# A change to a kernel

A Trainium2 kernel in Tile for eight cores. Each change is traced through the code before it is run; then its result is given, and at the end why.

## The inputs

From the reference program:

~~~python
kernel_name = 'mk_adj_ffn_d1_adj_r2_6eced2'
~~~

The reference program's inputs, by name, type and shape, before any split over the cores:

~~~text
x: bfloat16 [2048, 512]
adj: bfloat16 [2048, 2048]
L0_ffn_shared_w1: bfloat16 [1024, 512]
L0_ffn_shared_w2: bfloat16 [512, 1024]
L0_ffn_expert_w1: bfloat16 [8, 1024, 512]
L0_ffn_expert_w2: bfloat16 [8, 512, 1024]
L0_ffn_router_w: bfloat16 [8, 512]
L0_ffn_ln_gamma: bfloat16 [512]
L0_ffn_ln_beta: bfloat16 [512]
~~~

## The kernel

This version passes the check below.

~~~python
import numpy as np
import concourse.bass as bass
from concourse import mybir
from concourse.libnrt import CoreAddress, get_dma_mask_from_physical, logical_to_physical_core_id
AF = mybir.ActivationFunctionType
ALU = mybir.AluOpType
AX = mybir.AxisListType
BF = mybir.dt.bfloat16
F16 = mybir.dt.float16
F32 = mybir.dt.float32
I32 = mybir.dt.int32
G = [list(range(8))]
EPS = 1e-5
CAP = 64
SYNC = mybir.DependencyInfo(mybir.DependencyClass.Sync, mybir.DependencyReason.DATA)
def input_shard_spec():
    c8 = ("core_a", "core_b", "hbm")
    return {
        "x": (c8, None),
        "L0_ffn_shared_w1": (c8, None),
        "L0_ffn_shared_w2": (c8, None),
        "L0_ffn_expert_w1": (c8, None, None),
        "L0_ffn_expert_w2": (c8, None, None),
    }
def kernel(tc, ins, outs):
    nc = tc.nc
    E = mybir.EngineType
    with tc.sbuf_pool(name="sb", bufs=1) as sb, tc.psum_pool(name="ps", bufs=2) as ps:
        with tc.manual_schedule(engines={E.PE, E.Activation, E.DVE}):
            _body(tc, ins, outs, sb, ps)
SHARE = {"Hsx": "vd", "Hxx": "x1T", "ysx": "scr", "yrx": "q2", "PTx": "ub", "GPx": "xh", "Px": "xs"}
def _body(tc, ins, outs, sb, ps):
    nc = tc.nc
    E = mybir.EngineType
    x, adj, out = ins["x"], ins["adj"], outs[0]
    sw1, sw2 = ins["L0_ffn_shared_w1"], ins["L0_ffn_shared_w2"]
    ew1, ew2 = ins["L0_ffn_expert_w1"], ins["L0_ffn_expert_w2"]
    rw, gam, bet = ins["L0_ffn_router_w"], ins["L0_ffn_ln_gamma"], ins["L0_ffn_ln_beta"]
    v, s, g, pe = nc.vector, nc.scalar, nc.gpsimd, nc.tensor
    def T(shape, dt, name, tag=None, bufs=1):
        tag = tag or SHARE.get(name, name)
        return sb.tile(shape, dt, name=name, tag=tag, bufs=bufs)
    pid = nc.sync.partition_id()
    arow = T([128, 2, 2048], BF, "arow", "r1")
    acol = T([128, 16, 256], BF, "acol", "r0")
    xs = T([128, 2, 512], BF, "xs")
    gb = T([8, 128], BF, "gb")
    rwt = T([8, 512], BF, "rwt")
    slot = T([128, 512], F16, "slot")
    w1 = T([128, 8, 512], BF, "w1")
    w2 = T([128, 4, 1024], BF, "w2")
    s1 = T([128, 512], BF, "s1")
    s2 = T([64, 1024], BF, "s2")
    nc.scalar.dma_start(out=xs[:], in_=x[:, :].rearrange("(t p) d -> p t d", p=128))
    for t in range(2):
        nc.sync.dma_start(out=arow[:, t, :], in_=adj[bass.ds(pid * 256 + t * 128, 128), :])
    for h in range(2):
        nc.sync.dma_start(out=acol[:, 8 * h:8 * h + 8, :],
                          in_=adj[1024 * h:1024 * h + 1024, bass.ds(pid * 256, 256)].rearrange("(k p) c -> p k c", p=128))
    ones = T([128, 128], BF, "ones")
    v.memset(ones[:], 1.0)
    mhalf = T([128, 8], F32, "mhalf")
    v.memset(mhalf[:], -0.5)
    euler = T([128, 16], F32, "euler")
    g.memset(euler[:], float(np.e))
    warm_a = T([128, 1], F32, "warm_a")
    s.activation(warm_a[:], mhalf[:, 0:1], AF.Silu)
    wsrc = T([128, 512], BF, "wsrc")
    g.memset(wsrc[:], 0.0)
    ident = T([128, 128], BF, "ident")
    g.affine_select(out=ident[:], in_=ones[:], pattern=[[-1, 128]], compare_op=ALU.is_equal, fill=0.0, base=0, channel_multiplier=1)
    def warm(n, tag="w"):
        pw_ = ps.tile([128, 512], F32, name="pw_", tag=tag)
        for _ in range(n):
            pe.matmul(pw_[:], lhsT=wsrc[:, 0:128], rhs=wsrc[:], start=True, stop=True)
    st = T([128, 2, 6], F32, "st")
    mv = T([128, 2, 2], F32, "mv")
    for t in range(2):
        v.bn_stats(st[:, t, :], xs[:, t, :])
        v.bn_aggr(mv[:, t, :], st[:, t, :])
    ve = T([128, 2], F32, "ve")
    v.tensor_scalar(ve[:], mv[:, :, 1], EPS, None, ALU.add)
    rstd = T([128, 2], F32, "rstd")
    g.tensor_tensor(rstd[:], ve[:], mhalf[:, 0:2], ALU.pow)
    xh = T([128, 2, 512], BF, "xh")
    for t in range(2):
        v.tensor_scalar(xh[:, t, :], xs[:, t, :], mv[:, t, 0:1], rstd[:, t:t + 1], ALU.subtract, ALU.mult)
    V = T([128, 2, 8, 512], BF, "V", "big0")
    dK = T([128, 8, 2], F32, "dK")
    rsum = T([128, 2], F32, "rsum")
    dinv = T([128, 2], F32, "dinv")
    AT = T([128, 16, 256], BF, "AT")
    S = T([128, 16, 256], BF, "S")
    scr = T([128, 2048], BF, "scr")
    with tc.collective(replica_groups=G, shared_outs=[V[:], dK[:]], sems=3) as cl:
        def send_v(t):
            return cl.remote_dma_broadcast_einops(V[:, t], xh[:, t, :], remote_sem=cl.sems[t], repeat="R p f -> S p R f")
        incs = [send_v(0)]
        s.activation(scr[:], arow[:, 0, :], AF.Copy, accum_out=rsum[:, 0:1])
        scr3 = T([128, 2048], BF, "scr3", "q2")
        v.tensor_scalar(scr3[:], arow[:, 1, :], 1.0, 2.0, ALU.mult, ALU.add, accum_out=rsum[:, 1:2])
        pdeg = ps.tile([128, 2], F32, name="pdeg", tag="tp")
        def at_group(q):
            pt = ps.tile([128, 4, 256], BF, name="pt", tag="f1")
            for kk in range(4):
                k = q * 4 + kk
                for t in range(2):
                    pe.transpose(pt[:, kk, t * 128:(t + 1) * 128], arow[:, t, k * 128:(k + 1) * 128], ident[:])
            s.activation(AT[:, q * 4:q * 4 + 4, :], pt[:], AF.Copy)
        def sadd(q):
            v.tensor_tensor(S[:, q * 4:q * 4 + 4, :], AT[:, q * 4:q * 4 + 4, :], acol[:, q * 4:q * 4 + 4, :], ALU.add)
        def cdeg(ks):
            for t in range(2):
                for k in ks:
                    pe.matmul(pdeg[:, t:t + 1], lhsT=acol[:, k, t * 128:(t + 1) * 128], rhs=ones[:, 0:1], start=(t == 0 and k == 0), stop=(t == 1 and k == 15))
        warm(8)
        for q in range(3):
            at_group(q)
        cdeg(range(8))
        at_group(3)
        cdeg(range(8, 16))
        v.tensor_scalar(rsum[:, 0:1], rsum[:, 0:1], 2.0, None, ALU.add)
        sadd(0)
        sadd(1)
        dmx = T([128, 2], F32, "dmx")
        for t in range(2):
            v.tensor_scalar(dmx[:, t:t + 1], pdeg[:, t:t + 1], rsum[:, t:t + 1], 1e-30, ALU.add, ALU.max)
        dpw = T([128, 2], F32, "dpw")
        g.tensor_tensor(dpw[:], dmx[:], mhalf[:, 0:2], ALU.pow)
        deg2 = T([128, 2], F32, "deg2")
        v.tensor_tensor(deg2[:], pdeg[:], rsum[:], ALU.add)
        pos = T([128, 2], F32, "pos")
        v.tensor_scalar(pos[:], deg2[:], 0.0, float(np.sqrt(2.0)), ALU.is_gt, ALU.mult)
        dlast = v.tensor_tensor(dinv[:], dpw[:], pos[:], ALU.mult)
        incd = cl.remote_dma_broadcast_einops(dK[:], dinv[:], remote_sem=cl.sems[2], repeat="R p f -> S p R f")
        incs.append(send_v(1))
        cl.wait_inc(cl.sems[0], incs[0], acquire=[V[:, 0]])
        cl.wait_inc(cl.sems[2], incd, acquire=[dK[:]])
        cl.wait_inc(cl.sems[1], incs[1], acquire=[V[:, 1]])
    late = [
        nc.sync.dma_start(out=gb[0:4, :], in_=gam[:].rearrange("(a d) -> a d", a=4)),
        nc.sync.dma_start(out=gb[4:8, :], in_=bet[:].rearrange("(a d) -> a d", a=4)),
        nc.sync.dma_start(out=rwt[:], in_=rw[:, :]),
        nc.sync.dma_start(out=s1[:], in_=sw1[:, :]),
        nc.sync.dma_start(out=s2[:], in_=sw2[:, :]),
        nc.sync.dma_start(out=w1[:], in_=ew1[0, :, :].rearrange("(a p) d -> p a d", p=128)),
    ]
    for d in late:
        tc.add_manual_dep(d.ins, dlast.ins.name, SYNC, reason="behind the degree factors")
    sadd(2)
    sadd(3)
    hd = T([128, 2], F32, "hd")
    v.tensor_scalar(hd[:], dinv[:], 0.5, None, ALU.mult)
    d2 = T([128, 2], F32, "d2")
    v.tensor_tensor(d2[:], dinv[:], dinv[:], ALU.mult)
    vd = T([128, 2, 512], F32, "vd")
    for t in range(2):
        s.activation(vd[:, t, :], xh[:, t, :], AF.Identity, scale=d2[:, t:t + 1])
    tri = T([128, 128], BF, "tri")
    identf = T([128, 128], F32, "identf")
    rev = T([128, 8], F32, "rev")
    seg = T([1, 8], BF, "seg")
    consts = [
        g.affine_select(out=tri[:], in_=ones[:], pattern=[[1, 128]], compare_op=ALU.is_ge, fill=0.0, base=0, channel_multiplier=-1),
        g.tensor_copy(identf[:], ident[:]),
        g.iota(out=rev[:], pattern=[[-1, 8]], base=8, channel_multiplier=0, allow_small_or_imprecise_dtypes=True),
        g.iota(out=seg[:], pattern=[[256, 8]], base=0, channel_multiplier=0, allow_small_or_imprecise_dtypes=True),
        g.iota(out=slot[:], pattern=[[256, 8], [1, CAP]], base=1, channel_multiplier=0, allow_small_or_imprecise_dtypes=True),
    ]
    for c in consts:
        tc.add_manual_dep(c.ins, dlast.ins.name, SYNC, reason="behind the degree factors")
    pg = ps.tile([128, 40], BF, name="pg", tag="tp")
    gbf = T([128, 8], F32, "gbf")
    wrT = T([128, 4, 8], F32, "wrT")
    gW = T([128, 4, 16], F32, "gW")
    gs = T([128, 16], F32, "gs")
    gsum = T([128, 16], F32, "gsum")
    gsp = T([128, 2, 16], BF, "gsp")
    def rconst():
        pe.transpose(pg[:, 0:8], gb[:], ident[0:8, 0:8])
        for b in range(4):
            pe.transpose(pg[:, 8 + 8 * b:16 + 8 * b], rwt[:, b * 128:(b + 1) * 128], ident[0:8, 0:8])
    def rconst1():
        v.tensor_copy(gbf[:], pg[:, 0:8])
        v.tensor_copy(wrT[:], pg[:, 8:40].rearrange("p (b e) -> p b e", b=4))
        for h in range(2):
            v.tensor_tensor(gW[:, :, 8 * h:8 * h + 8], wrT[:], gbf[:, 4 * h:4 * h + 4].unsqueeze(2).to_broadcast([128, 4, 8]), ALU.mult)
        v.tensor_reduce(gsum[:], gW[:].rearrange("p b e -> p e b"), AX.X, ALU.add)
        v.tensor_copy(gsp[:, 0, :], gsum[:])
        v.tensor_tensor(gsp[:, 1, :], gsum[:], gsp[:, 0, :], ALU.subtract)
    def rconst2():
        pb = ps.tile([128, 16], F32, name="pb", tag="tp")
        for i in range(2):
            pe.matmul(pb[:], lhsT=ones[:], rhs=gsp[:, i, :], start=(i == 0), stop=(i == 1))
        s.activation(gs[:], pb[:], AF.Copy)
    asum = T([128, 12], F32, "asum")
    sc_w1 = T([128, 3, 8], F32, "sc_w1")
    sc_w2 = T([128, 3, 4], F32, "sc_w2")
    scr2 = T([128, 1024], BF, "scr2", "scr")
    def scales(dst, src, n, c=slice(None)):
        v.tensor_scalar(dst[:, 0, c], src, 1.0 / n, 1e-5, ALU.mult, ALU.max)
        v.tensor_scalar(dst[:, 1, c], dst[:, 0, c], 0.5, None, ALU.mult)
        v.tensor_scalar(dst[:, 2, c], dst[:, 0, c], -0.5, None, ALU.mult)
    def vabs(w, a, n, col):
        v.tensor_reduce(asum[:, col:col + 1], w[:, a, :], AX.X, ALU.add, apply_absolute_value=True)
    def quant(w, aa, n, sc, engs, scaled=False):
        quant_sub(w, aa, quant_cmp(w, aa, n, sc, scaled), engs)
    def quant_cmp(w, aa, n, sc, scaled=False):
        gl = []
        for a in aa:
            gt = T([128, n], BF, "gt", f"gt{n}", bufs=3 if n == 512 else 2)
            lt = T([128, n], BF, "lt", f"lt{n}", bufs=3 if n == 512 else 2)
            k, o = (sc[:, 0, a:a + 1], ALU.mult) if scaled else (None, ALU.bypass)
            v.tensor_scalar(gt[:], w[:, a, :], sc[:, 1, a:a + 1], k, ALU.is_gt, o)
            v.tensor_scalar(lt[:], w[:, a, :], sc[:, 2, a:a + 1], k, ALU.is_lt, o)
            gl.append((gt, lt))
        return gl
    def quant_sub(w, aa, gl, engs):
        for a, (gt, lt), eng in zip(aa, gl, engs):
            last = eng.tensor_tensor(w[:, a, :], gt[:], lt[:], ALU.subtract)
        return last
    W1T = T([128, 4, 1024], BF, "W1T", "r0")
    W2T = T([128, 8, 512], BF, "W2T", "r1")
    def w1tp(b):
        pq = ps.tile([128, 1024], BF, name="pq", tag="w")
        for a in range(8):
            pe.transpose(pq[:, a * 128:(a + 1) * 128], w1[:, a, b * 128:(b + 1) * 128], ident[:])
        return pq
    def w1tc(b, pq, eng):
        if eng is s:
            s.activation(W1T[:, b, :], pq[:], AF.Copy)
        else:
            eng.tensor_copy(W1T[:, b, :], pq[:])
    def w1t(b, eng):
        w1tc(b, w1tp(b), eng)
    def w2t(j, eng):
        pq = ps.tile([128, 8, 128], BF, name="pq", tag="w")
        for f in range(8):
            pe.transpose(pq[:, f, :], w2[:, j, f * 128:(f + 1) * 128], ident[:])
        o_ = W2T[:, :, j * 128:(j + 1) * 128]
        if eng is s:
            s.activation(o_, pq[:], AF.Copy)
        else:
            v.tensor_copy(o_, pq[:])
    ub = T([128, 2, 512], BF, "ub")
    U = T([128, 2, 8, 512], BF, "U", "big1")
    SW = T([128, 8, 1024], BF, "SW")
    sws = T([128, 1024], BF, "sws")
    ssum = T([128, 2], F32, "ssum")
    v.memset(ssum[:], 0.0)
    warm(7)
    korder = [2 * r + t for t in range(2) for r in range(8)]
    def sscl(ks):
        for k in ks:
            v.tensor_scalar(S[:, k, :], S[:, k, :], dK[:, k // 2, k % 2:k % 2 + 1], None, ALU.mult)
    def sscale(nm, src, n):
        sc = T([128, 4, 1], F32, nm)
        v.tensor_scalar(sc[:, 0, :], src, 1.0 / n, 1e-5, ALU.mult, ALU.max)
        v.tensor_scalar(sc[:, 1, :], sc[:, 0, :], -1.0, None, ALU.mult)
        v.tensor_scalar(sc[:, 2, :], sc[:, 0, :], 0.5, None, ALU.mult)
        v.tensor_scalar(sc[:, 3, :], sc[:, 0, :], -0.5, None, ALU.mult)
        return sc
    def squant(dst, src, sc, n):
        v.tensor_scalar(dst[:n, 0], src, sc[:n, 2, 0:1], sc[:n, 0, 0:1], ALU.is_gt, ALU.mult)
        v.tensor_scalar(dst[:n, 1], src, sc[:n, 3, 0:1], sc[:n, 1, 0:1], ALU.is_lt, ALU.mult)
    def tquant(dst_ps, q, c0, n=128):
        pe.matmul(dst_ps, lhsT=q[:n, 0, c0:c0 + 128], rhs=ident[:n, :n], start=True, stop=False)
        pe.matmul(dst_ps, lhsT=q[:n, 1, c0:c0 + 128], rhs=ident[:n, :n], start=False, stop=True)
    q1 = T([128, 2, 512], BF, "q1")
    q2 = T([128, 2, 1024], BF, "q2")
    pu = [ps.tile([128, 512], F32, name="pu", tag="acc") for _ in range(2)]
    def umm(m, ii):
        for i in ii:
            k = korder[i]
            pe.matmul(pu[m][:], lhsT=S[:, k, m * 128:(m + 1) * 128], rhs=V[:, i // 8, k // 2, :], start=(i == 0), stop=(i == 15))
    sscl(korder[0:16])
    s.activation(scr2[:, 0:512], s1[:], AF.Abs, accum_out=ssum[:, 0:1])
    s.activation(scr2[0:64, :], s2[:], AF.Abs, accum_out=ssum[0:64, 1:2])
    umm(0, range(8))
    umm(1, range(3))
    umm(0, range(8, 16))
    rconst()
    umm(1, range(3, 16))
    squant(q1, s1[:], sscale("sc_s1", ssum[:, 0:1], 512), 128)
    for c in (slice(0, 256), slice(256, 512)):
        lu = v.scalar_tensor_tensor(ub[:, 0, c], pu[0][:, c], hd[:, 0:1], vd[:, 0, c], ALU.mult, ALU.add)
    rconst1()
    pq = ps.tile([128, 512], F32, name="pqs", tag="tp")
    for b in range(4):
        tquant(pq[:, b * 128:(b + 1) * 128], q1, b * 128)
    lu = v.scalar_tensor_tensor(ub[:, 1, :], pu[1][:], hd[:, 1:2], vd[:, 1, :], ALU.mult, ALU.add)
    for ld in (nc.sync.dma_start(out=w2[:, 0:2, :], in_=ew2[0, 0:256, :].rearrange("(a p) f -> p a f", p=128)),
               nc.sync.dma_start(out=w2[:, 2:4, :], in_=ew2[0, 256:512, :].rearrange("(a p) f -> p a f", p=128))):
        tc.add_manual_dep(ld.ins, lu.ins.name, SYNC, reason="behind u")
    for a in range(8):
        s.activation(scr2[:, 0:512], w1[:, a, :], AF.Abs, accum_out=asum[:, a:a + 1])
    s.activation(sws[:, 0:512], pq[:], AF.Copy)
    def w2abs(a):
        s.activation(scr2[:], w2[:, a, :], AF.Abs, accum_out=asum[:, 8 + a:9 + a])
    squant(q2, s2[:], sscale("sc_s2", ssum[:, 1:2], 1024), 64)
    scales(sc_w1, asum[:, 0:8], 512)
    quant(w1, [0, 1], 512, sc_w1, [v, g])
    pz = [ps.tile([128, 512], F32, name="pz", tag="acc") for _ in range(2)]
    def zmm(t, m, rs, c=slice(0, 512)):
        for r in rs:
            pe.matmul(pz[m][:, c], lhsT=AT[:, 2 * r + t, m * 128:(m + 1) * 128], rhs=U[:, t, r, c],
                      start=(t == 0 and r == 0 and c.start == 0), stop=(t == 1 and r == 7))
    def share2():
        pq = ps.tile([128, 512], F32, name="pqs", tag="w")
        for b in range(8):
            tquant(pq[:, b * 64:(b + 1) * 64], q2, b * 128, 64)
        s.activation(sws[:, 512:1024], pq[:], AF.Copy)
    with tc.collective(replica_groups=G, shared_outs=[U[:], SW[:]], sems=4) as cl:
        parts = [(U[:, 0, :, 0:256], ub[:, 0, 0:256]), (U[:, 0, :, 256:512], ub[:, 0, 256:512]), (U[:, 1], ub[:, 1, :]), (SW[:], sws[:])]
        def bcast(n):
            return cl.remote_dma_broadcast_einops(*parts[n], remote_sem=cl.sems[n], repeat="R p f -> S p R f")
        incs = [bcast(n) for n in range(3)]
        for n in range(3):
            cl.wait_inc(cl.sems[n], incs[n], acquire=[parts[n][0]])
        zmm(0, 0, range(8), slice(0, 256))
        zmm(0, 0, range(8), slice(256, 512))
        rconst2()
        share2()
        cl.wait_inc(cl.sems[3], bcast(3), acquire=[SW[:]])
    quant(w1, [2, 3], 512, sc_w1, [v, g])
    quant(w1, [4, 5], 512, sc_w1, [g, g])
    quant(w1, [6], 512, sc_w1, [g])
    x1 = T([128, 2, 512], F32, "x1")
    x1T = T([128, 4, 256], F32, "x1T")
    xnb = T([128, 2, 512], BF, "xnb")
    st2 = T([128, 2, 6], F32, "st2")
    mv2 = T([128, 2, 2], F32, "mv2")
    rr = T([128, 2, 4], F32, "rr")
    zmm(0, 1, range(8))
    w2abs(0)
    w2abs(1)
    zmm(1, 0, range(8))
    px = [ps.tile([128, 4, 128], F32, name="px", tag="tp") for _ in range(2)]
    pl = ps.tile([128, 2, 8], F32, name="pl", tag="tp")
    cl_ = T([128, 2, 8], F32, "cl_")
    lg = T([128, 2, 8], F32, "lg")
    hT = T([128, 4, 256], BF, "hT")
    base = T([128, 2, 2, 256], F32, "base")
    hs = T([128, 8, 256], BF, "hs")
    def xpose(m):
        for b in range(4):
            pe.transpose(px[m][:, b, :], x1[:, m, b * 128:(b + 1) * 128], identf[:])
    def xcopy(m):
        s.activation(x1T[:, :, m * 128:(m + 1) * 128], px[m][:], AF.Copy)
    def stats(m):
        v.bn_stats(st2[:, m, :], x1[:, m, :])
        v.bn_aggr(mv2[:, m, :], st2[:, m, :])
        v.tensor_scalar(rr[:, m, 0:1], mv2[:, m, 1:2], 1.0 + EPS, EPS * EPS, ALU.mult, ALU.add)
        p_ = g.tensor_tensor(rr[:, m, 1:2], rr[:, m, 0:1], mhalf[:, 0:1], ALU.pow)
        v.tensor_scalar(rr[:, m, 3:4], mv2[:, m, 0:1], -1.0, None, ALU.mult)
        return p_
    def norm(m):
        v.tensor_tensor(rr[:, m, 2:3], rr[:, m, 3:4], rr[:, m, 1:2], ALU.mult)
        v.scalar_tensor_tensor(cl_[:, m, :], gs[:, 0:8], rr[:, m, 2:3], gs[:, 8:16], ALU.mult, ALU.add)
        v.tensor_scalar(xnb[:, m, :], x1[:, m, :], mv2[:, m, 0:1], rr[:, m, 1:2], ALU.subtract, ALU.mult)
    def plmm(m):
        for b in range(4):
            pe.matmul(pl[:, m, :], lhsT=x1T[:, b, m * 128:(m + 1) * 128], rhs=gW[:, b, 0:8], start=(b == 0), stop=(b == 3))
    def lgop(m):
        v.scalar_tensor_tensor(lg[:, m, :], pl[:, m, :], rr[:, m, 1:2], cl_[:, m, :], ALU.mult, ALU.add)
    v.tensor_tensor(x1[:, 0, :], pz[0][:], xs[:, 0, :], ALU.add)
    zmm(1, 1, range(0, 4))
    xpose(0)
    xcopy(0)
    stats(0)
    quant(w1, [7], 512, sc_w1, [g])
    w2abs(2)
    w2abs(3)
    zmm(1, 1, range(4, 8))
    v.tensor_tensor(x1[:, 1, :], pz[1][:], xs[:, 1, :], ALU.add)
    lp = stats(1)
    plmm(0)
    xpose(1)
    xcopy(1)
    w1t(0, s)
    w1t(1, s)
    plmm(1)
    norm(0)
    norm(1)
    lgop(0)
    lgop(1)
    pt = ps.tile([128, 4, 256], BF, name="pth", tag="tp")
    for b in range(4):
        for t in range(2):
            pe.transpose(pt[:, b, t * 128:(t + 1) * 128], xnb[:, t, b * 128:(b + 1) * 128], ident[:])
    for b in range(4):
        s.activation(hT[:, b, :], pt[:, b, :], AF.Identity, scale=gbf[:, b:b + 1], bias=gbf[:, 4 + b:5 + b])
    def shared1(fs):
        for f in fs:
            p1 = ps.tile([128, 256], F32, name="p1", tag="f1")
            for b in range(4):
                pe.matmul(p1[:], lhsT=SW[:, f, b * 128:(b + 1) * 128], rhs=hT[:, b, :], start=(b == 0), stop=(b == 3))
            s.activation(hs[:, f, :], p1[:], AF.Silu)
    def shared2(h):
        p2 = ps.tile([128, 2, 256], F32, name="p2s", tag="tp")
        for t in range(2):
            for f in range(8):
                pe.matmul(p2[:, t].rearrange("p (r d) -> p r d", r=4), lhsT=hs[:, f, t * 128:(t + 1) * 128],
                          rhs=SW[:, 4 * h:4 * h + 4, 512 + f * 64:512 + f * 64 + 64], start=(f == 0), stop=(f == 7))
        v.tensor_tensor(base[:, h], p2[:], x1[:, :, h * 256:(h + 1) * 256], ALU.add)
    mx = T([128, 2], F32, "mx")
    v.tensor_reduce(mx[:], lg[:], AX.X, ALU.max)
    cand = T([128, 2, 8], F32, "cand")
    for t in range(2):
        v.scalar_tensor_tensor(cand[:, t, :], lg[:, t, :], mx[:, t:t + 1], rev[:, 0:8], ALU.is_ge, ALU.mult)
    cm = T([128, 2], F32, "cm")
    v.tensor_reduce(cm[:], cand[:], AX.X, ALU.max)
    M = T([128, 2, 8], BF, "M")
    v.tensor_tensor(M[:], cand[:], cm[:].unsqueeze(2).to_broadcast([128, 2, 8]), ALU.is_equal)
    pq2 = w1tp(2)
    pq3 = w1tp(3)
    pc = ps.tile([128, 24], F32, name="pc", tag="tp")
    pe.matmul(pc[:, 0:8], lhsT=tri[:], rhs=M[:, 0, :], start=True, stop=False)
    pe.matmul(pc[:, 0:8], lhsT=ones[0:1, :], rhs=seg[:], start=False, stop=True)
    pe.matmul(pc[:, 8:16], lhsT=tri[:], rhs=M[:, 1, :], start=True, stop=False)
    pe.matmul(pc[:, 8:16], lhsT=ones[:], rhs=M[:, 0, :], start=False, stop=False)
    pe.matmul(pc[:, 8:16], lhsT=ones[0:1, :], rhs=seg[:], start=False, stop=True)
    pe.matmul(pc[:, 16:24], lhsT=ones[:], rhs=M[:, 0, :], start=True, stop=False)
    pe.matmul(pc[:, 16:24], lhsT=ones[:], rhs=M[:, 1, :], start=False, stop=True)
    pcs = T([128, 24], F32, "pcs")
    lmax = T([128, 1], F32, "lmax")
    def place(rnd, nm):
        P = T([128, 2, 512], BF, f"P{nm}")
        mc = T([128, 2, 8], F32, f"mc{nm}")
        col = T([128, 2], F32, f"col{nm}")
        src = pcs if rnd else pc
        v.scalar_tensor_tensor(mc[:].rearrange("p t e -> p (t e)"), src[:, 0:16], -float(CAP * rnd), M[:].rearrange("p t e -> p (t e)"), ALU.add, ALU.mult)
        v.tensor_reduce(col[:], mc[:], AX.X, ALU.add)
        for t in range(2):
            v.tensor_scalar(P[:, t, :], slot[:], col[:, t:t + 1], None, ALU.is_equal)
        return P
    def dispatch(P, nm):
        Hs = T([128, 8, 258], BF, f"Hs{nm}")
        Hx = T([128, 8, 258], BF, f"Hx{nm}")
        v.tensor_copy(Hs[:, :, 256:258], lmax[:].unsqueeze(2).to_broadcast([128, 8, 2]))
        for b in range(4):
            pd = ps.tile([128, 512], F32, name="pd", tag="acc" if b < 2 else "tp")
            for t in range(2):
                pe.matmul(pd[:], lhsT=xnb[:, t, b * 128:(b + 1) * 128], rhs=P[:, t, :], start=(t == 0), stop=(t == 1))
            o_ = Hs[:, :, b * 64:(b + 1) * 64]
            i_ = pd[:].rearrange("p (e c) -> p e c", e=8)
            if b % 2 == 0:
                v.tensor_scalar(o_, i_, gbf[:, b:b + 1], gbf[:, 4 + b:5 + b], ALU.mult, ALU.add)
            else:
                s.activation(o_, i_, AF.Identity, scale=gbf[:, b:b + 1], bias=gbf[:, 4 + b:5 + b])
        with tc.collective(replica_groups=G, shared_outs=[Hx[:]], sems=1) as cl:
            inc = cl.remote_dma_broadcast_einops(Hx[:], Hs[:], remote_sem=cl.sems[0], rearrange="R p S f -> S p R f")
            cl.wait_inc(cl.sems[0], inc, acquire=[Hx[:]])
        return Hx
    P0 = place(0, "a")
    dl = T([128, 2, 8], F32, "dl")
    ex = T([128, 2, 8], F32, "ex")
    es = T([128, 2], F32, "es")
    gate = T([128, 2], F32, "gate")
    v.tensor_copy(pcs[:], pc[:])
    v.tensor_reduce(lmax[:], pcs[:, 16:24], AX.X, ALU.max)
    w1tc(2, pq2, s)
    w1tc(3, pq3, v)
    shared1([0])
    v.tensor_tensor(dl[:], lg[:], mx[:].unsqueeze(2).to_broadcast([128, 2, 8]), ALU.subtract)
    g.tensor_tensor(ex[:].rearrange("p t e -> p (t e)"), euler[:], dl[:].rearrange("p t e -> p (t e)"), ALU.pow)
    Hx0 = dispatch(P0, "a")
    scales(sc_w2, asum[:, 8:12], 1024)
    shared1([1, 2, 3])
    gl0 = quant_cmp(w2, [0], 1024, sc_w2, True)
    gl1 = quant_cmp(w2, [1], 1024, sc_w2, True)
    quant_sub(w2, [1], gl1, [g])
    quant_sub(w2, [0], gl0, [v])
    shared1([4, 5])
    quant(w2, [2], 1024, sc_w2, [v], True)
    w2t(0, s)
    shared1([6, 7])
    quant(w2, [3], 1024, sc_w2, [v], True)
    w2t(1, s)
    w2t(2, v)
    gm = T([1, 1], F32, "gm")
    gi = T([1, 1], I32, "gi")
    v.tensor_reduce(gm[:], Hx0[0:1, :, 256], AX.X, ALU.max)
    v.tensor_copy(gi[:], gm[:])
    v.tensor_reduce(es[:], ex[:], AX.X, ALU.add)
    v.reciprocal(gate[:], es[:])
    shared2(0)
    w2t(3, v)
    def experts(Hx, P, nm, first=False):
        h1 = T([128, 8, 4, 128], BF, "h1")
        for f in range(8):
            p1 = ps.tile([128, 512], F32, name="p1", tag="f1")
            for b in range(4):
                pe.matmul(p1[:].rearrange("p (r c) -> p r c", r=8), lhsT=W1T[:, b, f * 128:(f + 1) * 128],
                          rhs=Hx[:, :, b * 64:(b + 1) * 64], start=(b == 0), stop=(b == 3))
            s.activation(h1[:, f].rearrange("p q (r i) -> p r q i", r=8),
                         p1[:].rearrange("p (r q i) -> p r q i", r=8, q=4), AF.Silu, scale=sc_w1[:, 0, f:f + 1])
        PT = T([128, 4, 256], BF, f"PT{nm}")
        GP = T([128, 2, 512], BF, f"GP{nm}")
        for t in range(2):
            v.tensor_scalar(GP[:, t, :].rearrange("p (q r i) -> p r q i", q=4, r=8),
                            P[:, t, :].rearrange("p (r q i) -> p r q i", r=8, q=4), gate[:, t:t + 1], None, ALU.mult)
        pt = ps.tile([128, 4, 256], BF, name="ptq", tag="tp")
        for q in range(4):
            for t in range(2):
                pe.transpose(pt[:, q, t * 128:(t + 1) * 128], GP[:, t, q * 128:(q + 1) * 128], ident[:])
        v.tensor_copy(PT[:], pt[:])
        ys = T([128, 2, 4, 256], BF, f"ys{nm}")
        yr = T([128, 2, 4, 256], BF, f"yr{nm}")
        with tc.collective(replica_groups=G, shared_outs=[yr[:]] + ([FO[:]] if first else []), sems=9 if first else 4) as cl:
            incs = []
            def pair(h, j):
                for i in range(2):
                    p2 = ps.tile([128, 256], F32, name="p2", tag="f1" if i else "acc")
                    for f in range(8):
                        pe.matmul(p2[:], lhsT=h1[:, f, 2 * j + i, :], rhs=W2T[:, f, h * 256:(h + 1) * 256], start=(f == 0), stop=(f == 7))
                    if i:
                        s.activation(ys[:, h, 2 * j + i, :], p2[:], AF.Copy)
                    else:
                        v.tensor_copy(ys[:, h, 2 * j + i, :], p2[:])
                incs.append(cl.remote_dma_broadcast_einops(yr[:, h, 2 * j:2 * j + 2, :], ys[:, h, 2 * j:2 * j + 2, :], remote_sem=cl.sems[2 * h + j],
                                                           rearrange="R (S i) q f -> S (R i) q f"))
            def arrive(i):
                cl.wait_inc(cl.sems[i], incs[i], acquire=[yr[:, i // 2, 2 * (i % 2):2 * (i % 2) + 2, :]])
            pair(0, 0)
            pair(0, 1)
            pair(1, 0)
            arrive(0)
            arrive(1)
            if first:
                rows(yr, PT, 0, slice(0, 1))
                send(cl, 4, [0], [0])
            pair(1, 1)
            if first:
                rows(yr, PT, 0, slice(1, 2))
                send(cl, 4, [1], [1])
            arrive(2)
            arrive(3)
            if first:
                shared2(1)
                rows(yr, PT, 1, slice(0, 1))
                rows(yr, PT, 1, slice(1, 2))
                send(cl, 4, [2, 3], [2, 3])
        return yr, PT
    def combine(yr, PT, h, ts=slice(0, 2)):
        po = ps.tile([128, 2, 256], F32, name="po", tag="w")
        for t in range(2)[ts]:
            for q in range(4):
                pe.matmul(po[:, t, :], lhsT=PT[:, q, t * 128:(t + 1) * 128], rhs=yr[:, h, q, :], start=(q == 0), stop=(q == 3))
        return po[:, ts]
    ov = out[:, :].rearrange("(r t p) (h d) -> h p r t d", p=128, t=2, h=2)
    fin = T([128, 2, 2, 256], BF, "fin")
    FO = T([128, 2, 8, 2, 256], BF, "FO", "big0")
    pieces = [(h, slice(t, t + 1)) for h in range(2) for t in range(2)]
    def rows(yr, PT, h, ts):
        v.tensor_tensor(fin[:, h, ts], combine(yr, PT, h, ts), base[:, h, ts], ALU.add)
    def send(cl, sem0, now, collect=()):
        for arm in tc.SwitchCoreId([E.Pool, E.SP]):
            me = arm.logical % 8
            node = arm.logical % 128
            root = logical_to_physical_core_id(node - me, arm.node_id_4)
            dst = CoreAddress.from_physical(root)
            if me:
                mask = get_dma_mask_from_physical(arm.pa.phys, root)
                for n in now:
                    h, ts = pieces[n]
                    cl.remote_dma(FO[:, h, me, ts, :], fin[:, h, ts], remote_sem=cl.sems[sem0 + n], pid=dst.pnc, routing_id=dst.rid,
                                  dma_engine_mask=mask, local_sem=cl.sems[sem0 + 4])
                if 3 in now:
                    cl.wait_inc(cl.sems[sem0 + 4], 4 * bin(mask).count("1"), acquire_for_writing=[fin[:]], block_collective=True)
                continue
            engines = 0
            for r in range(1, 8):
                engines += bin(get_dma_mask_from_physical(logical_to_physical_core_id(node + r, arm.node_id_4), root)).count("1")
            for n in now:
                h, ts = pieces[n]
                nc.sync.dma_start(out=ov[h][:, 0, ts, :], in_=fin[:, h, ts])
            for n in collect:
                    h, ts = pieces[n]
                    cl.wait_inc(cl.sems[sem0 + n], engines, acquire=[FO[:, h, :, ts, :]])
                    nc.sync.dma_start(out=ov[h][:, 1:8, ts, :], in_=FO[:, h, 1:8, ts, :])
    nmax = nc.values_load(gi[0:1, 0:1], min_val=0, max_val=256)
    with tc.If(nmax < CAP + 1):
        experts(Hx0, P0, "a", True)
~~~

## The check

Each version is built for the chip and then run in the instruction-level simulator with its race detector on. The run must end, and the outputs must be finite and agree with the reference within bounds. A version can fail by a data race, a semaphore race, a deadlock, NaN or inf, wrong values, a read of memory that it has not written, or a refusal by the build. The simulator fills memory that was never written with NaN and refuses most reads of bytes that still belong to an earlier tile. Tile gives a tile its slot at its first write; tiles of one tag take their slots in the order in which the code first writes them, while other ready work may be reordered; a deadlock over slots is found when the kernel is built.

## Change 1, to the kernel above

~~~diff
--- before.py
+++ after.py
@@ -12,6 +12,7 @@
 G = [list(range(8))]
 EPS = 1e-5
 CAP = 64
+SPILL = 32
 SYNC = mybir.DependencyInfo(mybir.DependencyClass.Sync, mybir.DependencyReason.DATA)
 def input_shard_spec():
     c8 = ("core_a", "core_b", "hbm")
@@ -28,7 +29,9 @@
     with tc.sbuf_pool(name="sb", bufs=1) as sb, tc.psum_pool(name="ps", bufs=2) as ps:
         with tc.manual_schedule(engines={E.PE, E.Activation, E.DVE}):
             _body(tc, ins, outs, sb, ps)
-SHARE = {"Hsx": "vd", "Hxx": "x1T", "ysx": "scr", "yrx": "q2", "PTx": "ub", "GPx": "xh", "Px": "xs"}
+SHARE = {f"{k}{n}": tag for n in "xy" for k, tag in
+         dict(Hs="vd", Hx="x1T", h1="S", ys="scr", yr="q2", PT="ub", GP="xh", P="xs").items()}
+SHARE.update(yry="AT", PTy="q1")
 def _body(tc, ins, outs, sb, ps):
     nc = tc.nc
     E = mybir.EngineType
@@ -160,11 +163,13 @@
     identf = T([128, 128], F32, "identf")
     rev = T([128, 8], F32, "rev")
     seg = T([1, 8], BF, "seg")
+    segf = T([128, 16], F32, "segf")
     consts = [
         g.affine_select(out=tri[:], in_=ones[:], pattern=[[1, 128]], compare_op=ALU.is_ge, fill=0.0, base=0, channel_multiplier=-1),
         g.tensor_copy(identf[:], ident[:]),
         g.iota(out=rev[:], pattern=[[-1, 8]], base=8, channel_multiplier=0, allow_small_or_imprecise_dtypes=True),
         g.iota(out=seg[:], pattern=[[256, 8]], base=0, channel_multiplier=0, allow_small_or_imprecise_dtypes=True),
+        g.iota(out=segf[:], pattern=[[0, 2], [256, 8]], base=0, channel_multiplier=0, allow_small_or_imprecise_dtypes=True),
         g.iota(out=slot[:], pattern=[[256, 8], [1, CAP]], base=1, channel_multiplier=0, allow_small_or_imprecise_dtypes=True),
     ]
     for c in consts:
@@ -424,25 +429,32 @@
     pe.matmul(pc[:, 16:24], lhsT=ones[:], rhs=M[:, 1, :], start=False, stop=True)
     pcs = T([128, 24], F32, "pcs")
     lmax = T([128, 1], F32, "lmax")
-    def place(rnd, nm):
-        P = T([128, 2, 512], BF, f"P{nm}")
+    def place(lo, w, nm):
+        P = T([128, 2, 8 * w], BF, f"P{nm}")
         mc = T([128, 2, 8], F32, f"mc{nm}")
         col = T([128, 2], F32, f"col{nm}")
-        src = pcs if rnd else pc
-        v.scalar_tensor_tensor(mc[:].rearrange("p t e -> p (t e)"), src[:, 0:16], -float(CAP * rnd), M[:].rearrange("p t e -> p (t e)"), ALU.add, ALU.mult)
+        Mf = M[:].rearrange("p t e -> p (t e)")
+        mcf = mc[:].rearrange("p t e -> p (t e)")
+        if lo:
+            v.scalar_tensor_tensor(mcf, pcs[:, 0:16], -float(lo), segf[:], ALU.add, ALU.is_gt)
+            v.tensor_tensor(mcf, mcf, Mf, ALU.mult)
+            v.scalar_tensor_tensor(mcf, pcs[:, 0:16], -float(lo), mcf, ALU.add, ALU.mult)
+        else:
+            v.tensor_tensor(mcf, pc[:, 0:16], Mf, ALU.mult)
         v.tensor_reduce(col[:], mc[:], AX.X, ALU.add)
         for t in range(2):
-            v.tensor_scalar(P[:, t, :], slot[:], col[:, t:t + 1], None, ALU.is_equal)
+            v.tensor_scalar(P[:, t, :].rearrange("p (e c) -> p e c", e=8), slot[:].rearrange("p (e c) -> p e c", e=8)[:, :, 0:w],
+                            col[:, t:t + 1], None, ALU.is_equal)
         return P
-    def dispatch(P, nm):
-        Hs = T([128, 8, 258], BF, f"Hs{nm}")
-        Hx = T([128, 8, 258], BF, f"Hx{nm}")
-        v.tensor_copy(Hs[:, :, 256:258], lmax[:].unsqueeze(2).to_broadcast([128, 8, 2]))
+    def dispatch(P, w, nm):
+        Hs = T([128, 8, 4 * w + 2], BF, f"Hs{nm}")
+        Hx = T([128, 8, 4 * w + 2], BF, f"Hx{nm}")
+        v.tensor_copy(Hs[:, :, 4 * w:], lmax[:].unsqueeze(2).to_broadcast([128, 8, 2]))
         for b in range(4):
-            pd = ps.tile([128, 512], F32, name="pd", tag="acc" if b < 2 else "tp")
+            pd = ps.tile([128, 8 * w], F32, name="pd", tag="acc" if b < 2 else "tp")
             for t in range(2):
                 pe.matmul(pd[:], lhsT=xnb[:, t, b * 128:(b + 1) * 128], rhs=P[:, t, :], start=(t == 0), stop=(t == 1))
-            o_ = Hs[:, :, b * 64:(b + 1) * 64]
+            o_ = Hs[:, :, b * w:(b + 1) * w]
             i_ = pd[:].rearrange("p (e c) -> p e c", e=8)
             if b % 2 == 0:
                 v.tensor_scalar(o_, i_, gbf[:, b:b + 1], gbf[:, 4 + b:5 + b], ALU.mult, ALU.add)
@@ -452,7 +464,7 @@
             inc = cl.remote_dma_broadcast_einops(Hx[:], Hs[:], remote_sem=cl.sems[0], rearrange="R p S f -> S p R f")
             cl.wait_inc(cl.sems[0], inc, acquire=[Hx[:]])
         return Hx
-    P0 = place(0, "a")
+    P0 = place(0, CAP, "a")
     dl = T([128, 2, 8], F32, "dl")
     ex = T([128, 2, 8], F32, "ex")
     es = T([128, 2], F32, "es")
@@ -464,7 +476,7 @@
     shared1([0])
     v.tensor_tensor(dl[:], lg[:], mx[:].unsqueeze(2).to_broadcast([128, 2, 8]), ALU.subtract)
     g.tensor_tensor(ex[:].rearrange("p t e -> p (t e)"), euler[:], dl[:].rearrange("p t e -> p (t e)"), ALU.pow)
-    Hx0 = dispatch(P0, "a")
+    Hx0 = dispatch(P0, CAP, "a")
     scales(sc_w2, asum[:, 8:12], 1024)
     shared1([1, 2, 3])
     gl0 = quant_cmp(w2, [0], 1024, sc_w2, True)
@@ -486,75 +498,86 @@
     v.reciprocal(gate[:], es[:])
     shared2(0)
     w2t(3, v)
-    def experts(Hx, P, nm, first=False):
-        h1 = T([128, 8, 4, 128], BF, "h1")
-        for f in range(8):
-            p1 = ps.tile([128, 512], F32, name="p1", tag="f1")
-            for b in range(4):
-                pe.matmul(p1[:].rearrange("p (r c) -> p r c", r=8), lhsT=W1T[:, b, f * 128:(f + 1) * 128],
-                          rhs=Hx[:, :, b * 64:(b + 1) * 64], start=(b == 0), stop=(b == 3))
-            s.activation(h1[:, f].rearrange("p q (r i) -> p r q i", r=8),
-                         p1[:].rearrange("p (r q i) -> p r q i", r=8, q=4), AF.Silu, scale=sc_w1[:, 0, f:f + 1])
-        PT = T([128, 4, 256], BF, f"PT{nm}")
-        GP = T([128, 2, 512], BF, f"GP{nm}")
-        for t in range(2):
-            v.tensor_scalar(GP[:, t, :].rearrange("p (q r i) -> p r q i", q=4, r=8),
-                            P[:, t, :].rearrange("p (r q i) -> p r q i", r=8, q=4), gate[:, t:t + 1], None, ALU.mult)
-        pt = ps.tile([128, 4, 256], BF, name="ptq", tag="tp")
-        for q in range(4):
+    def experts(parts, first=False):
+        work = []
+        for Hx, P, w, nm in parts:
+            nq = w // 16
+            h1 = T([128, 8, nq, 128], BF, f"h1{nm}")
+            for f in range(8):
+                p1 = ps.tile([128, 8 * w], F32, name="p1", tag="f1")
+                for b in range(4):
+                    pe.matmul(p1[:].rearrange("p (r c) -> p r c", r=8), lhsT=W1T[:, b, f * 128:(f + 1) * 128],
+                              rhs=Hx[:, :, b * w:(b + 1) * w], start=(b == 0), stop=(b == 3))
+                s.activation(h1[:, f].rearrange("p q (r i) -> p r q i", r=8),
+                             p1[:].rearrange("p (r q i) -> p r q i", r=8, q=nq), AF.Silu, scale=sc_w1[:, 0, f:f + 1])
+            PT = T([128, nq, 256], BF, f"PT{nm}")
+            GP = T([128, 2, 8 * w], BF, f"GP{nm}")
             for t in range(2):
-                pe.transpose(pt[:, q, t * 128:(t + 1) * 128], GP[:, t, q * 128:(q + 1) * 128], ident[:])
-        v.tensor_copy(PT[:], pt[:])
-        ys = T([128, 2, 4, 256], BF, f"ys{nm}")
-        yr = T([128, 2, 4, 256], BF, f"yr{nm}")
-        with tc.collective(replica_groups=G, shared_outs=[yr[:]] + ([FO[:]] if first else []), sems=9 if first else 4) as cl:
+                v.tensor_scalar(GP[:, t, :].rearrange("p (q r i) -> p r q i", q=nq, r=8),
+                                P[:, t, :].rearrange("p (r q i) -> p r q i", r=8, q=nq), gate[:, t:t + 1], None, ALU.mult)
+            pt = ps.tile([128, nq, 256], BF, name="ptq", tag="tp")
+            for q in range(nq):
+                for t in range(2):
+                    pe.transpose(pt[:, q, t * 128:(t + 1) * 128], GP[:, t, q * 128:(q + 1) * 128], ident[:])
+            v.tensor_copy(PT[:], pt[:])
+            ys = T([128, 2, nq, 256], BF, f"ys{nm}")
+            yr = T([128, 2, nq, 256], BF, f"yr{nm}")
+            work.append((h1, ys, yr, PT, nq))
+        back = [(yr, PT, nq) for _, _, yr, PT, nq in work]
+        groups = [(k, q) for k, w_ in enumerate(work) for q in range(0, w_[4], 2)]
+        ng = len(groups)
+        outs_ = [yr[:] for yr, _, _ in back] + ([FO[:]] if first else [])
+        with tc.collective(replica_groups=G, shared_outs=outs_, sems=2 * ng + (5 if first else 0)) as cl:
             incs = []
             def pair(h, j):
+                k, q0 = groups[j]
+                h1, ys, yr, _, _ = work[k]
                 for i in range(2):
                     p2 = ps.tile([128, 256], F32, name="p2", tag="f1" if i else "acc")
                     for f in range(8):
-                        pe.matmul(p2[:], lhsT=h1[:, f, 2 * j + i, :], rhs=W2T[:, f, h * 256:(h + 1) * 256], start=(f == 0), stop=(f == 7))
+                        pe.matmul(p2[:], lhsT=h1[:, f, q0 + i, :], rhs=W2T[:, f, h * 256:(h + 1) * 256], start=(f == 0), stop=(f == 7))
                     if i:
-                        s.activation(ys[:, h, 2 * j + i, :], p2[:], AF.Copy)
+                        s.activation(ys[:, h, q0 + i, :], p2[:], AF.Copy)
                     else:
-                        v.tensor_copy(ys[:, h, 2 * j + i, :], p2[:])
-                incs.append(cl.remote_dma_broadcast_einops(yr[:, h, 2 * j:2 * j + 2, :], ys[:, h, 2 * j:2 * j + 2, :], remote_sem=cl.sems[2 * h + j],
+                        v.tensor_copy(ys[:, h, q0 + i, :], p2[:])
+                incs.append(cl.remote_dma_broadcast_einops(yr[:, h, q0:q0 + 2, :], ys[:, h, q0:q0 + 2, :], remote_sem=cl.sems[ng * h + j],
                                                            rearrange="R (S i) q f -> S (R i) q f"))
-            def arrive(i):
-                cl.wait_inc(cl.sems[i], incs[i], acquire=[yr[:, i // 2, 2 * (i % 2):2 * (i % 2) + 2, :]])
-            pair(0, 0)
-            pair(0, 1)
-            pair(1, 0)
+            def arrive(h):
+                for j, (k, q0) in enumerate(groups):
+                    cl.wait_inc(cl.sems[ng * h + j], incs[ng * h + j], acquire=[work[k][2][:, h, q0:q0 + 2, :]])
+            for j in range(ng):
+                pair(0, j)
+            for j in range(ng - 1):
+                pair(1, j)
             arrive(0)
+            if first:
+                rows(back, 0, slice(0, 1))
+                send(cl, 2 * ng, [0])
+            pair(1, ng - 1)
+            if first:
+                rows(back, 0, slice(1, 2))
+                send(cl, 2 * ng, [1])
             arrive(1)
             if first:
-                rows(yr, PT, 0, slice(0, 1))
-                send(cl, 4, [0], [0])
-            pair(1, 1)
-            if first:
-                rows(yr, PT, 0, slice(1, 2))
-                send(cl, 4, [1], [1])
-            arrive(2)
-            arrive(3)
-            if first:
                 shared2(1)
-                rows(yr, PT, 1, slice(0, 1))
-                rows(yr, PT, 1, slice(1, 2))
-                send(cl, 4, [2, 3], [2, 3])
-        return yr, PT
-    def combine(yr, PT, h, ts=slice(0, 2)):
+                rows(back, 1, slice(0, 1))
+                rows(back, 1, slice(1, 2))
+                send(cl, 2 * ng, [2, 3])
+        return back
+    def combine(back, h, ts=slice(0, 2)):
         po = ps.tile([128, 2, 256], F32, name="po", tag="w")
+        tiles = [(yr, PT, q) for yr, PT, nq in back for q in range(nq)]
         for t in range(2)[ts]:
-            for q in range(4):
-                pe.matmul(po[:, t, :], lhsT=PT[:, q, t * 128:(t + 1) * 128], rhs=yr[:, h, q, :], start=(q == 0), stop=(q == 3))
+            for n, (yr, PT, q) in enumerate(tiles):
+                pe.matmul(po[:, t, :], lhsT=PT[:, q, t * 128:(t + 1) * 128], rhs=yr[:, h, q, :], start=(n == 0), stop=(n == len(tiles) - 1))
         return po[:, ts]
     ov = out[:, :].rearrange("(r t p) (h d) -> h p r t d", p=128, t=2, h=2)
     fin = T([128, 2, 2, 256], BF, "fin")
     FO = T([128, 2, 8, 2, 256], BF, "FO", "big0")
     pieces = [(h, slice(t, t + 1)) for h in range(2) for t in range(2)]
-    def rows(yr, PT, h, ts):
-        v.tensor_tensor(fin[:, h, ts], combine(yr, PT, h, ts), base[:, h, ts], ALU.add)
-    def send(cl, sem0, now, collect=()):
+    def rows(back, h, ts):
+        v.tensor_tensor(fin[:, h, ts], combine(back, h, ts), base[:, h, ts], ALU.add)
+    def send(cl, sem0, now):
         for arm in tc.SwitchCoreId([E.Pool, E.SP]):
             me = arm.logical % 8
             node = arm.logical % 128
@@ -575,10 +598,33 @@
             for n in now:
                 h, ts = pieces[n]
                 nc.sync.dma_start(out=ov[h][:, 0, ts, :], in_=fin[:, h, ts])
-            for n in collect:
-                    h, ts = pieces[n]
-                    cl.wait_inc(cl.sems[sem0 + n], engines, acquire=[FO[:, h, :, ts, :]])
-                    nc.sync.dma_start(out=ov[h][:, 1:8, ts, :], in_=FO[:, h, 1:8, ts, :])
+            for n in now:
+                h, ts = pieces[n]
+                cl.wait_inc(cl.sems[sem0 + n], engines, acquire=[FO[:, h, :, ts, :]])
+                nc.sync.dma_start(out=ov[h][:, 1:8, ts, :], in_=FO[:, h, 1:8, ts, :])
+    def more(lo):
+        P = place(lo, CAP, "x")
+        add(experts([(dispatch(P, CAP, "x"), P, CAP, "x")]))
+        if lo + CAP < 256:
+            with tc.If(nmax > lo + CAP):
+                more(lo + CAP)
+    def add(back):
+        for h in range(2):
+            v.tensor_tensor(base[:, h], combine(back, h)[:], base[:, h], ALU.add)
+    first = (Hx0, P0, CAP, "a")
     nmax = nc.values_load(gi[0:1, 0:1], min_val=0, max_val=256)
-    with tc.If(nmax < CAP + 1):
-        experts(Hx0, P0, "a", True)
+    with tc.If(nmax < CAP + 1) as fits:
+        experts([first], True)
+    with fits.Else():
+        P1 = place(CAP, SPILL, "y")
+        back = experts([first, (dispatch(P1, SPILL, "y"), P1, SPILL, "y")], True)
+        with tc.If(nmax > CAP + SPILL):
+            add(back)
+            more(CAP + SPILL)
+            for h in range(2):
+                v.tensor_copy(fin[:, h], base[:, h])
+            with tc.collective(replica_groups=G, shared_outs=[FO[:]], sems=5) as cl:
+                for arm in tc.SwitchCoreId([E.Pool]):
+                    if arm.logical % 8 == 0:
+                        cl.wait_entry_barrier(synchronizes=[FO[:]])
+                send(cl, 0, [0, 1, 2, 3])
~~~

### Trace

1. Hunks in order.
 - Constant `SPILL = 32`.
 - `SHARE` is rebuilt for names ending in x and y. It adds h1 on "S", `yry` on "AT" and `PTy` on "q1".
 - New tile `segf` [128,16] F32 and its iota.
 - `place(lo, w, nm)` has a new mask path and a width.
 - `dispatch(P, w, nm)` gets widths from `w`.
 - `experts(parts, first)` has a list of parts, groups, `sems=2 * ng + 5`, and tag "h1" becomes "h1a".
 - `combine` and `rows` take a list.
 - `send` loses `collect`.
 - New `more`, `add`, and an `Else` with nested `If`s and a last collective on `FO`.

2. Which branch runs? Previously the only writer of `out` was inside `tc.If(nmax < CAP + 1)`. That version passes, so on these inputs nmax is at most 64. `lmax` travels in every core's `Hx`, and `gi` takes the maximum over `Hx0[0:1, :, 256]`, so all cores agree. With w=64, `4 * w` is 256, so the column read is unchanged. The If arm therefore decides the values; the Else arm must still build.

3. `place(0, CAP, "a")`: `v.tensor_tensor(mcf, pc[:, 0:16], Mf, ALU.mult)` replaces (pc + -0.0)*M. It has one PSUM input and one SBUF input, so it stays within the Trainium skill's limit of one PSUM tensor input for VectorE. `P` compares 3-D views of [128,8,64], where `[:, :, 0:64]` is the whole slot row. The result is the same.

4. The If arm in `experts`: w=64 gives nq=4, groups (0,0) and (0,2), ng=2, and 4+5=9 semaphores.
 - `pair(0,0)` uses q 0..1, sem 0, incs[0].
 - `pair(0,1)` uses q 2..3, sem 1, incs[1].
 - `pair(1,0)` uses sem 2, incs[2].
 - `arrive(0)` waits on sems 0 and 1.
 - After `send(cl, 4, [0])`, `pair(1,1)` uses sem 3, incs[3].
 - `arrive(1)` waits on sems 2 and 3.
 
 `send` uses 4..7 and local 8. This is the former order and numbering exactly.

5. Does dropping `collect` move a root wait? Every old call passed equal lists: [0],[0]; [1],[1]; [2,3],[2,3]. The new loop over `now` issues the same waits in the same places. Peers' piece 0 needs the root's `pair(0, *)`, which is issued before the root's wait, so no circle arises.

6. `combine` in the If arm: four tiles, start at n=0 and stop at n=3, with t=0 complete before t=1 starts. Each call there takes one t and a `po` tile of its own, so the finished t=0 half survives. That matches the former matmuls.

7. Else arm, `place(lo, ...)` with lo 64, 96, 160 or 224. `pcs` is copied from `pc` before use, and `segf` is written by its iota, whose pattern of 2 by 8 fills 16 columns with 256e twice. For rank 65, lo=64, e=3: 833-64=769 > 768 gives 1, times M, then 769*1. Slot 768+1 is hit. Rank 64 gives 768 > 768, which is false, so col is 0 and no slot holds 0. The largest slot is 1856, exact in F16. In-place `mcf` is same-index, with one output and SBUF inputs, so it is legal.

8. The SPILL part: nq=2, `p1` is [128,256] F32, and `Hx[:, :, b*32:(b+1)*32]` lies inside 130 columns. `h1y` is [128,8,2,128]; with r=8, i=16 the views fit. Groups are (0,0), (0,2), (1,0); ng=3. incs are appended h0: 0,1,2; then h1: 3,4; then after `arrive(0)` 5. `arrive(1)` reads 3..5, by then present. Semaphores are 6+5=11, with the highest index 2*3+4=10.

9. Do shared tags close a slot cycle at build? Each old tile's last read against the new first write:
 - "S": last `umm`, long before `h1y`.
 - "AT": last `zmm(1,1,...)`.
 - "q1": `tquant`.
 - "vd": `ub`.
 - "x1T": `plmm(1)`.
 - "scr": `w2abs(3)`.
 - "q2": `share2`.
 - "xh": `vd`, `send_v`.
 - "xs": the `x1` adds.
 - "ub": `bcast`.
 
 y tiles against x tiles: `add(back)` reads `yry` and `PTy`, whose tags no x tile uses. `Py`, `GPy`, `h1y`, `ysy`, `Hxy` finish inside `experts` before `more`. Each `more` level finishes `add` before recursing. No reader follows a later tile's first write.

10. The a-tiles are created once in each arm: `h1a`, `PTa`, `GPa`, `ysa`, `yra`. The If copies have their last reads in the If, ahead of the Else in code order. `fin` and `FO` are first written in the If arm and reused in the Else. How slot waits cross arms is the builder's matter and not printed; no line shows a cycle.

11. Sizes. `h1x` is 8*4*128*2=8192, equal to S. `Hsx` and `Hxx` are 8*258*2=4128 against 4096, +32 each. `segf` plus four small mc/col tiles add under 300 bytes. The large tiles add up to about 195,000 bytes, small ones near 4 KiB, against about 212,992 usable. Space holds with more than 10 KiB free. PSUM keeps tags w, tp, f1 and acc, two banks each.

12. `pd` for SPILL is [128,256] F32 on acc/tp, and each is evacuated before the second reuse. Matmul outputs stay at or below 512 columns. `add` reads one PSUM tile and `base`, which is legal. `base[:, 1]` is written by `shared2(1)` in `experts(..., True)` before `add`.

13. `more`: lo=96, then 160 < 256 recurses; lo=160, then 224 < 256 recurses; lo=224, 288 stops. Ranks 97..256 are covered, and `nmax` is set before any call.

14. Could the last collective race on `FO`? The root sends nothing there, but `cl.wait_entry_barrier(synchronizes=[FO[:]])` is placed on its Pool arm. Non-roots end their first sends with `acquire_for_writing=[fin[:]]`, so the new `fin` copies come after that. Sems 0..3 and local 4 fit `sems=5`. Whether broadcast sources such as `Hsy` are held until every peer has received them lies in builder code that is not shown, and only the Else would meet it.

15. Weighing: the executed arm repeats the passing order, numbers and shapes. The riskiest new access is the reuse of "vd", "S" and "AT" within Else. Code order closes slot cycles there (step 9), and nmax ≤ 64 keeps it from running. The residual risk is a builder check on nested branches or the entry barrier. A pass is expected.

Verdict before the run: it passes the check (chance of passing: 82 in 100).

### Result

The version passed the check.

## Why change 1 passed

A near version deadlocked:

~~~text
concourse.bass_interp.DeadlockException: Deadlock detected!
Tile yrx_7535 (needed by I-7536, InstRemoteDMABroadcastHostgenTriggerAnt from kernel.py::529) is waiting for a slot of tag 'q2' of pool 'sb' (bufs=1); all of that tag's slots are held by yry_4214.
Tile PTx_7520 (needed by I-7533, InstTensorCopy from kernel.py::521) is waiting for a slot of tag 'ub' of pool 'sb' (bufs=1); all of that tag's slots are held by PTy_4203.
Tile p2_7580 (needed by I-7581, InstMatmult from kernel.py::537) is waiting for a slot of tag 'acc' of pool 'ps' (bufs=2); all of that tag's slots are held by p2_7538, p2_7559.
[cut]
~~~

From that version to this one:

~~~diff
--- before.py
+++ after.py
@@ -32,4 +32,5 @@
 SHARE = {f"{k}{n}": tag for n in "xy" for k, tag in
          dict(Hs="vd", Hx="x1T", h1="S", ys="scr", yr="q2", PT="ub", GP="xh", P="xs").items()}
+SHARE.update(yry="AT", PTy="q1")
 def _body(tc, ins, outs, sb, ps):
     nc = tc.nc
~~~

The weak place is the never-taken Else arm, which must still build. `back` holds `yry` and `PTy`, allocated in the Else outside `with tc.If(nmax > CAP + SPILL):`, while their last reads, in `add(back)`, lie inside that If. The x tiles of `more` are written in the same If.

The line that keeps it right is `SHARE.update(yry="AT", PTy="q1")`. Without it `yry` shares "q2" with `yrx`, and `PTy` shares "ub" with `PTx`. The near version's message names exactly these: `yrx_7535` waits for 'q2' held by `yry_4214`, and `PTx_7520` for 'ub' held by `PTy_4203`. The blocked `InstTensorCopy` for `PTx` likely then keeps DVE from emptying `p2_7538` and `p2_7559`, so 'acc' runs out.

Code order alone did not help, since `add(back)` precedes `more` in both versions. Likely rule, inferred from message and code: a tile made outside an If and read inside it is released only after the If, so a tile inside that If cannot wait for its slot. "AT" and "q1" are used by no x tile. The other y tiles have their last read before the nested If, and each `yrx` is read by `add` before the next If opens.

The taken arm keeps the old order, semaphores and shapes. The Else's values are not run.

On a chip. No chip run of this version is shown, and a pass in the simulator leaves that open.

The trace in hindsight. The forecast was right. Step 9 decided it: "`yry` and `PTy`, whose tags no x tile uses" is the separation that the near version lacks. One label in step 9 is wrong without harm: it lists `w2abs(3)` as the last read of "scr", but that line only writes `scr2`, which nothing reads. The recount holds: 9 and 11 semaphores, 8192 and 4128 bytes, and tiles of 1 KiB and more of 194,688 bytes against "about 195,000". Step 15's "Code order closes slot cycles there" is true of the tags it names but does not see that code order alone is not enough: on "q2" and "ub" the near version has the same order and deadlocks. Steps 10 and 14 leaned on unseen builder code. The pass settles step 10's doubt about a build cycle; step 14's, over broadcast sources in the Else, stays open, not run.

To carry over. When a change reads tiles from outside a nested If within it, check that no tile first written in that If shares their single-slot tag, even if the reads come earlier in code order.
